# A change to a kernel

A Trainium2 kernel in Tile. Each change is traced through the code before it is run; then its result is given, and at the end why.

## The inputs

From the reference program:

~~~python
kernel_name = 'mk_cond_resid_d1_seqx_r2_855ae6'
def setup_inputs(seed: int=0):
    np.random.seed(seed)
    _w = jnp.asarray
    def _rec_inputs():
        import jax
        import jax.numpy as jnp
        _rk = jax.random.key(seed)
        x = -0.000125 + 0.9999 * jax.random.normal(jax.random.fold_in(_rk, 1), (8, 512, 1024), jnp.float32)
        _lenS = 512 - jax.random.randint(jax.random.fold_in(_rk, 7), (8,), 0, max(1, 512 // 4) + 1, jnp.int32)
        _lenS2 = 512 - jax.random.randint(jax.random.fold_in(_rk, 8), (8,), 0, max(1, 512 // 4) + 1, jnp.int32)
        cond_2048 = 7.82532e-05 + 0.0100527 * jax.random.normal(jax.random.fold_in(_rk, 11), (8, 1024), jnp.float32)
        return (x, cond_2048)
    x, cond_2048 = _rec_inputs()
    def _L0_cond_setup():
        import jax, jax.numpy as jnp
        import numpy as np
        NUM_BLOCKS = 8
        NUM_LAYERS = 4
        EPS = 1e-06
        key = jax.random.key(seed)
        ks = jax.random.split(key, 6)
        B, S, H = (4, 2048, 1024)
        inputs = jax.random.normal(ks[0], (B, S, H), dtype=jnp.float32)
        query_vectors = jax.random.normal(ks[1], (NUM_LAYERS, H), dtype=jnp.float32) * 0.01
        lim = float(np.sqrt(6.0 / (H + H)))
        Wk = jax.random.uniform(ks[2], (H, H), minval=-lim, maxval=lim, dtype=jnp.float32)
        Wo = jax.random.uniform(ks[3], (H, H), minval=-lim, maxval=lim, dtype=jnp.float32)
        rms_weight = jnp.ones((H,), dtype=jnp.float32)
        ln_gamma = jnp.ones((H,), dtype=jnp.float32)
        ln_beta = jnp.zeros((H,), dtype=jnp.float32)
        return {'inputs': inputs, 'layer_idx': 1, 'rms_weight': rms_weight, 'query_vectors': query_vectors, 'Wk': Wk, 'Wo': Wo, 'ln_gamma': ln_gamma, 'ln_beta': ln_beta}
    _L0_cond_all = _L0_cond_setup()
    _L0_cond_in = {k: v for k, v in _L0_cond_all.items() if k in ('rms_weight', 'Wk', 'Wo', 'ln_gamma', 'ln_beta')}
    del _L0_cond_all
    return {'x': x, 'cond_2048': cond_2048, 'L0_cond_rms_weight': _L0_cond_in['rms_weight'], 'L0_cond_Wk': _L0_cond_in['Wk'], 'L0_cond_Wo': _L0_cond_in['Wo'], 'L0_cond_ln_gamma': _L0_cond_in['ln_gamma'], 'L0_cond_ln_beta': _L0_cond_in['ln_beta']}
~~~

## The kernel

This version passes the check below. Parts that the changes do not touch are left out, as marked.

~~~python
from contextlib import ExitStack
import concourse.bass as bass
import concourse.tile as tile
from concourse import mybir
from concourse.masks import make_identity
from concourse._compat import with_exitstack
F32 = mybir.dt.float32
AF = mybir.ActivationFunctionType
ALU = mybir.AluOpType
AX = mybir.AxisListType
P = 128
EPS = 1e-6
# ... lines 13 to 25 stand in the diff
        self.seen = {}
        self.slots = {}
        self.at = {}
    def add(self, eng, us, due, fn, reads=(), writes=(), claim=None, use=None, release=False, frees=None, mb=0.0):
        n = len(self.steps)
        deps = set()
        writes = tuple(writes) + ((("slot", use or claim[1]),) if use or claim else ())
        for k in reads:
            w, _ = self.seen.get(k, (None, []))
            if w is not None:
                deps.add(w)
        for k in writes:
            w, rs = self.seen.get(k, (None, []))
            if w is not None:
                deps.add(w)
            deps.update(rs)
        for k in reads:
            self.seen.setdefault(k, (None, []))[1].append(n)
        for k in writes:
            self.seen[k] = (n, [])
        deps.discard(n)
        self.steps.append(dict(
            n=n, eng=eng, us=us, due=due, fn=fn, deps=deps, mb=mb, claim=claim,
            release=(use or claim[1]) if release else None, frees=frees,
        ))
        return n
    def order(self):
        steps = self.steps
        left = [len(s["deps"]) for s in steps]
        users = [[] for _ in steps]
        for s in steps:
            for d in s["deps"]:
                users[d].append(s["n"])
        ready_at = [0.0] * len(steps)
        waiting = {}
        for s in steps:
            waiting.setdefault(s["eng"], set())
            if not left[s["n"]]:
                waiting[s["eng"]].add(s["n"])
        free = {e: 0.0 for e in waiting}
        wire = 0.0
        start = [None] * len(steps)
        done = [None] * len(steps)
        def earliest(n):
            t = ready_at[n]
            if steps[n]["claim"]:
                t = max(t, min(self.slots[steps[n]["claim"][0]].values(), default=1e9))
            return t
        for _ in steps:
            best = None
            for e, w in waiting.items():
                if not w:
                    continue
                when = {n: earliest(n) for n in w}
                t = max(free[e], min(when.values()))
                n = min((n for n in w if when[n] <= t + 1e-9), key=lambda n: (steps[n]["due"], n))
                if best is None or (t, n) < best[:2]:
                    best = (t, n, e)
            t, n, e = best
            assert t < 1e8, "no slot will come free"
            s = steps[n]
            waiting[e].discard(n)
            start[n] = t
# ... lines 89 to 95 stand in the diff
                have = self.slots[pool]
                i = min(have, key=lambda i: have[i])
                del have[i]
                self.at[name] = (pool, i)
            if s["release"]:
                pool, i = self.at[s["release"]]
                self.slots[pool][i] = done[n] + HOP_US
            if s["frees"]:
# ... lines 104 to 110 stand in the diff
                    waiting[steps[u]["eng"]].add(u)
        self.start, self.done = start, done
        return sorted(range(len(steps)), key=lambda n: (start[n], n))
@with_exitstack
def block_attn_resid_kernel(
    ctx: ExitStack,
    tc: tile.TileContext,
    x: bass.AP,
    cond: bass.AP,
    rms_w: bass.AP,
    wk: bass.AP,
    wo: bass.AP,
    gamma: bass.AP,
    beta: bass.AP,
    out: bass.AP,
):
    nc = tc.nc
    B, S, H = x.shape
    HC = H // P
    HALF = 512
    QU = H // 4
    assert sum(GROUPS) == B
    PE, DVE, ACT, POOL, SP = "PE", "DVE", "ACT", "POOL", "SP"
    sb = ctx.enter_context(tc.tile_pool(name="sb", bufs=1))
    ps = ctx.enter_context(tc.tile_pool(name="ps", bufs=1, space=bass.MemoryType.PSUM))
    ctx.enter_context(tc.manual_schedule())
    def alloc(name, shape, dtype=F32):
# ... lines 138 to 143 stand in the diff
    at = 0
    for n, g in enumerate(GROUPS):
        lo, hi = at * S, (at + g) * S
        groups.append(dict(
            n=n, g=g, rows=4 * g, tiles=4 * g // RT, first=4 * at, slot=[],
            x_v=xf[lo:hi].rearrange("(p t r) h -> t p r h", p=P, r=RT),
            out_v=of[lo:hi].rearrange("(p t r) h -> t p r h", p=P, r=RT),
        ))
        at += g
    sizes = sorted(set(GROUPS))
    xs = [alloc(f"x{s}", [P, RT, H]) for s in range(XSLOTS)]
# ... lines 155 to 187 stand in the diff
    junk3 = alloc("junk3", [P, 32], mybir.dt.bfloat16)
# ... lines 189 to 228 stand in the diff
    def keep(t, pattern, base, mult, key):
        pool(lambda: nc.gpsimd.affine_select(
            out=t, in_=t, pattern=pattern, compare_op=ALU.is_ge, fill=0.0, base=base, channel_multiplier=mult,
        ), [key])
    def spots(t, pattern, base, key, value=1.0):
        pool(lambda: nc.gpsimd.affine_select(
            out=t, in_=t, pattern=pattern, compare_op=ALU.not_equal, fill=value, base=base, channel_multiplier=1,
        ), [key])
    fill(ident, 0.0, "ident")
    spots(ident, [[-1, P]], 0, "ident")
    for g in sizes:
        n = 16 // g
        fill(blk[g], 1.0, f"blk{g}")
        keep(blk[g], [[-n, 32]], 0, 1, f"blk{g}")
        keep(blk[g], [[n, 32]], n - 1, -1, f"blk{g}")
    fill(ones, 1.0, "ones")
    fill(diag, 0.0, "diag")
# ... lines 246 to 259 stand in the diff
            v = pick[g][:, k, :].rearrange("p (r i m) -> p r i m", r=2, i=2)[:, :, :, 1 : 1 + g]
            fill(v, -1.0, f"pick{g}")
# ... lines 262 to 270 stand in the diff
        spots(v[:, :, :, :1], [[0, 2], [-2, 2], [-1, 1]], -k, "gpick", -1.0 / H)
        spots(v[:, :, :, 1:], [[0, 2], [-2, 2], [0, 31]], -4 - k, "gpick")
    for g in sizes:
        w = P // g
        fill(ind[g], 1.0, f"ind{g}")
# ... lines 276 to 287 stand in the diff
            for j in range(4):
                nc.tensor.matmul(
# ... lines 290 to 297 stand in the diff
                    nc.tensor.matmul(
# ... lines 299 to 326 stand in the diff
            for r in range(RT):
                for j in range(4):
                    nc.tensor.matmul(
                        bank(f"bs{n}")[32 * j : 32 * j + 32, :QU], blk[G["g"]], xs[G["slot"][t]][:, r, bass.ts(j, QU)],
                        start=(t == 0 and r == 0), stop=(t == G["tiles"] - 1 and r == RT - 1),
# ... lines 332 to 460 stand in the diff
        name = f"proj{G['n']}.1"
        add(ACT, 0.4, due, lambda: nc.scalar.activation(vw, bank(name)[:, :QU], AF.Identity, scale=wcol),
# ... lines 463 to 485 stand in the diff
        def go():
            for k in range(2):
# ... lines 488 to 567 stand in the diff
                nc.tensor.matmul(tp[t][:, h, :], square[:, :P], square[:, :HALF], start=True, stop=True)
        add(PE, 0.6, -50, go, reads=["square"], writes=[f"t{t}.0", f"t{t}.1"], frees=("t", t))
    G0 = groups[0]
    load_w(0, 0)
    for _ in range(G0["tiles"]):
        load_x(G0)
    for q in range(1, 4):
        load_w(0, q)
# ... lines 576 to 599 stand in the diff
            if rest:
                load_x(rest.pop(0))
    free_slots.extend(wslot[which, RT * q][0] for which in range(2) for q in range(4))
    fill_loads(len(free_slots))
    def attention(G):
        f = ROW_US * G["first"] - LEAD_US
        for t in range(G["tiles"]):
            block_sums(G, t, f)
        to_columns(G, f)
        project(G, 0, f, 2)
        softmax(G, f)
        project(G, 1, f + 1, 2)
# ... lines 612 to 634 stand in the diff
        plan.steps[n]["fn"]()
_INS = [
    "x", "cond_2048", "L0_cond_rms_weight", "L0_cond_Wk", "L0_cond_Wo", "L0_cond_ln_gamma", "L0_cond_ln_beta",
]
_OUTS = [((8, 512, 1024), "float32")]
def kernel(**inputs):
    import numpy as _np
    import concourse.bacc as _bacc
    import concourse.tile as _tile
    from concourse import mybir as _mybir
    from concourse.bass_utils import run_bass_kernel_spmd as _run
    nc = _bacc.Bacc("TRN2", target_bir_lowering=False, num_devices=1)
    arrays, args = {}, []
    for name in _INS:
# ... lines 649 to 659 left out
~~~

## The check

Each version is built for the chip and then run in the instruction-level simulator with its race detector on. The run must end, and the outputs must be finite and agree with the reference within bounds. A version can fail by a data race, a semaphore race, a deadlock, NaN or inf, wrong values, a read of memory that it has not written, or a refusal by the build. The simulator fills memory that was never written with NaN and refuses most reads of bytes that still belong to an earlier tile. Tile gives a tile its slot at its first write; tiles of one tag take their slots in the order in which the code first writes them, while other ready work may be reordered; a deadlock over slots is found when the kernel is built.

## Change 1, to the kernel above

~~~diff
--- before.py
+++ after.py
@@ -13,13 +13,18 @@
 LAYER = 1
 NBLK = 8
 RT = 2
-GROUPS = (1, 1, 2, 2, 2)
+GROUPS = (1, 1, 2, 4)
 XSLOTS = 13
 TSLOTS = 2
 BSLOTS = 4
-ROW_US = 2.4
-LEAD_US = 14.0
+UNIT = 4
+AHEAD = 6
+ROW_US = 2.6
+LEAD_US = 16.0
 HOP_US = 0.2
+DRAIN_US = 0.05
+MB_US = 2.57
+BY_VECTOR = ((0, 6), (1, 1), (1, 4), (1, 7))
 class Plan:
     def __init__(self):
         self.steps = []
@@ -89,7 +94,7 @@
             free[e] = t + s["us"]
             done[n] = free[e]
             if s["mb"]:
-                wire = max(wire, free[e] + 1.2) + s["mb"] * 2.57
+                wire = max(wire, free[e] + 1.2) + s["mb"] * MB_US
                 done[n] = wire + 1.0
             if s["claim"]:
                 pool, name = s["claim"]
@@ -104,7 +109,7 @@
                 pool, i = s["frees"]
                 self.slots[pool][i] = done[n] + HOP_US
             for u in users[n]:
-                hop = HOP_US if steps[u]["eng"] != e else 0.06
+                hop = HOP_US if steps[u]["eng"] != e else DRAIN_US
                 ready_at[u] = max(ready_at[u], done[n] + hop)
                 left[u] -= 1
                 if not left[u]:
@@ -138,6 +143,8 @@
         return sb.tile(shape, dtype, tag=name, name=name)
     def flat(t):
         return t.rearrange("p a b -> p (a b)")
+    plan = Plan()
+    add = plan.add
     xf = x.rearrange("b s h -> (b s) h")
     of = out.rearrange("b s h -> (b s) h")
     groups = []
@@ -155,33 +162,30 @@
     wT = [alloc("wkT", [P, HC, H]), alloc("woT", [P, HC, H])]
     tp = [ps.tile([P, 2, HALF], F32, tag=f"t{s}", name=f"t{s}") for s in range(TSLOTS)]
     bp = [ps.tile([P, HALF], F32, tag=f"b{s}", name=f"b{s}") for s in range(BSLOTS)]
-    plan = Plan()
-    add = plan.add
-    plan.slots = {"t": {}, "b": {0: 0.0, 1: 0.0}}
+    plan.slots = {"t": {}, "b": {s: 0.0 for s in range(BSLOTS)}}
     def bank(name):
         return bp[plan.at[name][1]]
     def wide(name):
-        return flat(tp[plan.at[name][1]])
+        return tp[plan.at[name][1]]
     ident = alloc("ident", [P, P])
     ones = alloc("ones", [P, P])
     diag = alloc("diag", [P, 32])
     gam = alloc("gam", [P, H])
     qw = alloc("qw", [P, QU])
+    cr = wT[1][0:4, 7, 0 : 2 * QU].rearrange("p (a k) -> p a k", a=2)
     gb = alloc("gb", [8, QU])
-    cr = wT[1][0:4, 7, 0 : 2 * QU].rearrange("p (a k) -> p a k", a=2)
     gpick = alloc("gpick", [8, 2, P])
     blk = {g: alloc(f"blk{g}", [P, 32]) for g in sizes}
-    spread = {g: alloc(f"spread{g}", [P, 4, P if g > 1 else 1]) for g in sizes}
-    spread0 = alloc("spread0", [P, 1])
-    pick0 = alloc("pick0", [P, 2, P])
+    spread = {g: alloc(f"spread{g}", [P, P if g > 1 else 1]) for g in sizes}
     pick = {g: alloc(f"pick{g}", [P, 2, P]) for g in sizes}
     ind = {g: alloc(f"ind{g}", [P, g]) for g in sizes}
-    NST = 3
-    stat = [alloc(f"stat{i}", [P, RT, 2, 32]) for i in range(NST)]
-    lts = [alloc(f"lt{i}", [P, P]) for i in range(NST)]
-    bss = alloc("bss", [P, QU])
-    blkT = [alloc(f"blkT{i}", [P, 2, 4, 32]) for i in range(2)]
+    pick0 = alloc("pick0", [P, P])
+    NST = 2
+    stat = [alloc(f"stat{i}", [P, UNIT, 2, 32]) for i in range(NST)]
+    lts = [alloc(f"lt{i}", [P, UNIT // RT, P]) for i in range(NST)]
+    blkT = [alloc(f"blkT{i}", [P, HC, 32]) for i in range(2)]
     vw = alloc("vw", [P, QU])
+    vw3 = alloc("vw3", [P, QU])
     pb = [alloc(f"pb{i}", [P, H]) for i in range(2)]
     tab = [alloc(f"tab{i}", [P, HALF]) for i in range(3)]
     junk2 = alloc("junk2", [P, QU], mybir.dt.bfloat16)
@@ -189,40 +193,51 @@
     square = alloc("square", [P, H], mybir.dt.bfloat16)
     sd = alloc("sd", [P, 2])
     sdd = alloc("sdd", [P, 2, 32])
-    cv, cs = alloc("cv", [P, 16]), alloc("cs", [P, 16])
-    mx, es, wcol = alloc("mx", [P, 2]), alloc("es", [P, 2]), alloc("wcol", [P, 1])
-    NU = 6
-    usum = [alloc(f"usum{i}", [P, RT]) for i in range(NU)]
-    ussq = [alloc(f"ussq{i}", [P, RT]) for i in range(NU)]
-    upow = [alloc(f"upow{i}", [P, 2, RT]) for i in range(NU)]
-    ustd = [t[:, 0, :] for t in upow]
-    urs = [t[:, 1, :] for t in upow]
-    expo = alloc("expo", [P, 2])
+    cv, cs, c0, ca = (alloc(n, [P, 32]) for n in ("cv", "cs", "c0", "ca"))
+    mx, es, wcol = alloc("mx", [P, 4]), alloc("es", [P, 4]), alloc("wcol", [P, 1])
+    eps_t = alloc("eps", [P, 1])
+    NU = 4
+    ussq, uv, ur0, ua, urs, ustd = (
+        [alloc(f"{n}{i}", [P, UNIT]) for i in range(NU)] for n in ("ussq", "uv", "ur0", "ua", "urs", "ustd")
+    )
     nc.scalar.preload_act_table_set("natural_log_exp_and_others")
-    turn = [0]
+    order_of_loads = [0]
     wslot = {}
     free_slots = list(range(XSLOTS))
-    def next_slot():
-        turn[0] += 1
-        return free_slots.pop(0)
+    def load_due():
+        order_of_loads[0] += 1
+        return -1000 + order_of_loads[0]
     def load_w(which, q):
-        s = next_slot()
-        src = (wk, wo)[which].rearrange("(e p) h -> e p h", p=P)
+        s = free_slots.pop(0)
+        w = (wk, wo)[which]
         for r in range(RT):
             e = RT * q + r
             wslot[which, e] = (s, r)
-            add(SP, 0.4, -1000 + turn[0], lambda s=s, r=r, e=e, src=src: nc.sync.dma_start(out=xs[s][:, r, :], in_=src[e]),
-                writes=[f"x{s}.{r}"], mb=0.5)
+            due = load_due()
+            if (which, e) in BY_VECTOR:
+                for a in range(4):
+                    dst = xs[s][32 * a : 32 * a + 32, r, :].rearrange("k (b h) -> k b h", b=4)
+                    src = w[P * e : P * e + P, QU * a : QU * a + QU].rearrange("(b k) h -> k b h", k=32)
+                    add(SP, 0.15, due, lambda dst=dst, src=src: nc.sync.dma_start(out=dst, in_=src),
+                        writes=[f"x{s}.{r}.{a}"], mb=0.125)
+            else:
+                add(SP, 0.4, due, lambda s=s, r=r, e=e, w=w: nc.sync.dma_start(
+                    out=xs[s][:, r, :], in_=w[P * e : P * e + P, :]),
+                    writes=[f"x{s}.{r}.{a}" for a in range(4)], mb=0.5)
+    def x_keys(s, r):
+        return [f"x{s}.{r}.{a}" for a in range(4)]
     def load_x(G):
-        s = next_slot()
+        s = free_slots.pop(0)
         t = len(G["slot"])
         G["slot"].append(s)
-        add(SP, 0.4, -1000 + turn[0], lambda: nc.sync.dma_start(out=xs[s], in_=G["x_v"][t]),
-            writes=[f"x{s}.{r}" for r in range(RT)], mb=1.0)
-    for t, src in ((cr[:, 0, :], cond[LAYER]), (cr[:, 1, :], rms_w), (gb[0:4, :], gamma), (gb[4:8, :], beta)):
+        add(SP, 0.4, load_due(), lambda: nc.sync.dma_start(out=xs[s], in_=G["x_v"][t]),
+            writes=x_keys(s, 0) + x_keys(s, 1), mb=1.0)
+    for t, src, key in (
+        (cr[:, 0, :], cond[LAYER], "cr"), (cr[:, 1, :], rms_w, "cr"), (gb[0:4, :], gamma, "gb"), (gb[4:8, :], beta, "gb")
+    ):
         add(ACT, 0.1, -1000, lambda t=t, src=src: nc.scalar.dma_start(out=t, in_=src.rearrange("(j k) -> j k", j=4)),
-            writes=["cr" if t is not None and src is not gamma and src is not beta else "gb"], mb=0.004)
-    def pool(fn, writes, reads=(), us=0.2):
+            writes=[key], mb=0.004)
+    def pool(fn, writes, reads=(), us=0.25):
         add(POOL, us, -900, fn, reads=reads, writes=writes)
     def fill(t, v, key):
         pool(lambda: nc.gpsimd.memset(t, v), [key])
@@ -246,14 +261,16 @@
     for j in range(4):
         spots(diag, [[-1, 32]], -32 * j, "diag")
     for g in sizes:
-        fill(spread[g], 1.0, f"spread{g}")
+        fill(spread[g], 0.0, f"spread{g}")
         w = P // g if g > 1 else 1
-        v = spread[g].rearrange("p j (b i) -> p j b i", b=g)
-        keep(v, [[-32, 4], [-8, g], [0, w]], 0, 1, f"spread{g}")
-        keep(v, [[32, 4], [8, g], [0, w]], 7, -1, f"spread{g}")
-    pool(lambda: nc.gpsimd.tensor_copy(spread0, spread[1][:, 0, :]), ["spread0"], ["spread1"])
-    for j in range(1, 4):
-        pool(lambda j=j: nc.gpsimd.tensor_tensor(spread0, spread0, spread[1][:, j, :], ALU.add), ["spread0"], ["spread1"])
+        v = spread[g].rearrange("p (b i) -> p b i", b=g)
+        for j in range(4):
+            def row(j=j, v=v, w=w, g=g):
+                nc.gpsimd.memset(v[32 * j : 32 * j + 32], 1.0)
+            pool(row, [f"spread{g}"])
+        for j in range(4):
+            keep(v[32 * j : 32 * j + 32], [[-8, g], [0, w]], 0, 1, f"spread{g}")
+            keep(v[32 * j : 32 * j + 32], [[8, g], [0, w]], 7, -1, f"spread{g}")
     for g in sizes:
         fill(pick[g], 0.0, f"pick{g}")
         for k in range(2):
@@ -262,9 +279,9 @@
             keep(v, [[0, 2], [-64, 2], [-8, g]], -32 * k, 1, f"pick{g}")
             keep(v, [[0, 2], [64, 2], [8, g]], 32 * k + 7, -1, f"pick{g}")
     fill(pick0, 0.0, "pick0")
-    for i in range(2):
-        v = pick0[:, i, :].rearrange("p (r i m) -> p r i m", r=2, i=2)[:, :, i, 1]
-        pool(lambda v=v: nc.gpsimd.tensor_scalar(v, spread0.to_broadcast([P, 2]), -1.0, None, ALU.mult), ["pick0"], ["spread0"])
+    pool(lambda: nc.gpsimd.tensor_scalar(
+        pick0.rearrange("p (r i m) -> p r i m", r=2, i=2)[:, :, 1, 1], spread[1].to_broadcast([P, 2]), -1.0, None, ALU.mult),
+        ["pick0"], ["spread1"])
     fill(gpick, 0.0, "gpick")
     for k in range(2):
         v = gpick[:, k, :].rearrange("p (r i m) -> p r i m", r=2, i=2)
@@ -276,12 +293,10 @@
         keep(ind[g], [[-w, g]], 0, 1, f"ind{g}")
         keep(ind[g], [[w, g]], w - 1, -1, f"ind{g}")
     fill(square, 0.0, "square")
-    fill(expo[:, 0:1], 0.5, "expo")
-    fill(expo[:, 1:2], -0.5, "expo")
+    fill(eps_t, EPS, "eps")
     for i in range(NST):
         fill(stat[i], 0.0, f"stat{i}")
     def vectors():
-        W1 = [f"w1.{e}.1" for e in range(4)]
         add(DVE, 0.4, -500, lambda: nc.vector.tensor_tensor(cr[:, 0, :], cr[:, 0, :], cr[:, 1, :], ALU.mult),
             reads=["cr"], writes=["cr"])
         def spread_q():
@@ -290,8 +305,9 @@
                     bank("qw")[32 * j : 32 * j + 32, :QU], ident[0:4, j : j + 1].to_broadcast([4, 32]), cr[:, 0, :],
                     start=True, stop=True, tile_position=(0, 32 * j),
                 )
-        add(PE, 0.5, -500, spread_q, reads=["cr", "ident"], writes=W1, claim=("b", "qw"))
+        add(PE, 0.5, -500, spread_q, reads=["cr", "ident"], writes=[f"w1.{e}.1" for e in range(4)], claim=("b", "qw"))
         add(ACT, 0.4, -500, lambda: nc.scalar.copy(qw, bank("qw")[:, :QU]), writes=["qw"], use="qw", release=True)
+    def gamma_rows(due):
         for i in range(2):
             def go(i=i):
                 for j in range(2):
@@ -299,28 +315,37 @@
                         bank(f"gam{i}")[:, j * QU : (j + 1) * QU],
                         ident[0:8, 2 * i + j : 2 * i + j + 1].to_broadcast([8, P]), gb, start=True, stop=True,
                     )
-            add(PE, 0.5, -300, go, reads=["gb", "ident"], claim=("b", f"gam{i}"))
-            add(ACT, 0.62, -300, lambda i=i: nc.scalar.copy(gam[:, i * HALF : (i + 1) * HALF], bank(f"gam{i}")),
+            add(PE, 1.0, due, go, reads=["gb", "ident"], claim=("b", f"gam{i}"))
+            add(ACT, 0.62, due, lambda i=i: nc.scalar.copy(gam[:, i * HALF : (i + 1) * HALF], bank(f"gam{i}")),
                 writes=[f"gam.{i}"], use=f"gam{i}", release=True)
     tturn = [0]
     def transpose_w(which, e, due):
         s, r = wslot[which, e]
+        if (which, e) in BY_VECTOR:
+            for b in range(4):
+                def go(b=b):
+                    nc.vector.transpose(
+                        wT[which][:, :, P * e + 32 * b : P * e + 32 * b + 32],
+                        xs[s][:, r, QU * b : QU * b + QU].rearrange("p (h c) -> p c h", c=HC),
+                    )
+                add(DVE, 0.33, due, go, reads=x_keys(s, r), writes=[f"w{which}.{e}.{i}" for i in range(2)])
+            return
         for i in range(2):
-            n = tturn[0] % 4
+            n = tturn[0] % (2 * TSLOTS)
             tturn[0] += 1
-            bank, key = tp[n // 2][:, n % 2, :], f"t{n // 2}.{n % 2}"
-            def go(i=i, bank=bank):
+            half, key = tp[n // 2][:, n % 2, :], f"t{n // 2}.{n % 2}"
+            def go(i=i, half=half):
                 for c in range(4):
-                    nc.tensor.transpose(bank[:, bass.ts(c, P)], xs[s][:, r, bass.ts(4 * i + c, P)], ident)
-            add(PE, 0.5, due, go, reads=[f"x{s}.{r}", "ident"], writes=[key])
-            def copy(i=i, bank=bank):
+                    nc.tensor.transpose(half[:, bass.ts(c, P)], xs[s][:, r, 4 * i + c :: HC], ident)
+            add(PE, 0.57, due, go, reads=x_keys(s, r) + ["ident"], writes=[key])
+            def copy(i=i, half=half):
                 dst = wT[which][:, 4 * i : 4 * i + 4, e * P : (e + 1) * P]
-                src = bank.rearrange("p (c k) -> p c k", c=4)
+                src = half.rearrange("p (c k) -> p c k", c=4)
                 if i:
                     nc.vector.tensor_copy(dst, src)
                 else:
                     nc.scalar.copy(dst, src)
-            add(DVE if i else ACT, 0.62, due, copy, writes=[f"w{which}.{e}.{i}", key])
+            add(DVE if i else ACT, 0.69 if i else 0.62, due, copy, writes=[f"w{which}.{e}.{i}", key])
     def block_sums(G, t, due):
         n = G["n"]
         def go():
@@ -332,129 +357,119 @@
                     )
         s = G["slot"][t]
         last = G["slot"][-1]
-        add(PE, 1.0, due, go, reads=[f"x{s}.0", f"x{s}.1", f"blk{G['g']}"] + ([f"x{last}.0"] if n > 1 else []),
+        add(PE, 1.05, due, go, reads=x_keys(s, 0) + x_keys(s, 1) + [f"blk{G['g']}"] + (x_keys(last, 0) if n > 1 else []),
             claim=None if t else ("b", f"bs{n}"), use=f"bs{n}" if t else None)
     def to_columns(G, due):
         n = G["n"]
         b = blkT[n % 2]
-        add(ACT, 0.4, due, lambda: nc.scalar.copy(bss, bank(f"bs{n}")[:, :QU]), writes=["bss"], use=f"bs{n}", release=True)
-        def go():
-            for c in range(2):
-                nc.tensor.transpose(bank(f"pblk{n}")[:, c * P : c * P + P], bss[:, bass.ts(c, P)], ident)
-        add(PE, 0.35, due, go, reads=["bss", "ident"], claim=("b", f"pblk{n}"))
-        add(DVE, 0.42, due, lambda: nc.vector.tensor_copy(
-            b.rearrange("p c j m -> p (c j m)"), bank(f"pblk{n}")[:, :QU]),
-            writes=[f"blkT{n % 2}"], use=f"pblk{n}", release=True)
-    def project(G, which, due, pair):
+        add(DVE, 0.42, due, lambda: nc.vector.transpose(
+            b, bank(f"bs{n}")[:, :QU].rearrange("p (h c) -> p c h", c=HC)),
+            writes=[f"blkT{n % 2}"], use=f"bs{n}", release=True)
+    def w_keys(which, es, c0, c1):
+        return [f"w{which}.{e}.{i}" for e in es for i in range(2) if 4 * i < c1 and 4 * i + 4 > c0]
+    def project(G, which, due, pair, quarters=4):
         n = G["n"]
         b = blkT[n % 2]
         name = f"proj{n}.{which}"
         for c0 in range(0, HC, pair):
             def go(c0=c0):
                 for c in range(c0, c0 + pair):
-                    for j in range(4):
+                    for j in range(quarters):
                         nc.tensor.matmul(
-                            bank(name)[32 * j : 32 * j + 32, :QU], b[:, c % 2, c // 2, :],
+                            bank(name)[32 * j : 32 * j + 32, :QU], b[:, c, :],
                             wT[which][:, c, bass.ts(j, QU)], start=(c == 0), stop=(c == HC - 1),
                         )
-            add(PE, 0.28 * pair, due, go, reads=[f"blkT{n % 2}"] + [
-                f"w{which}.{e}.{i}" for e in range(8) for i in {c // 4 for c in range(c0, c0 + pair)}
-            ] + ([f"sums{n}"] if which else []),
+            add(PE, 0.28 * pair, due, go,
+                reads=[f"blkT{n % 2}"] + w_keys(which, range(2 * quarters), c0, c0 + pair)
+                + ([f"sums{n}"] if which and n else []),
                 claim=None if c0 else ("b", name), use=name if c0 else None)
-    def project_part(G, which, e, due):
-        b = blkT[G["n"] % 2]
-        o = bp[2 + e // 4][:, (e % 4) * P : (e % 4 + 1) * P]
+    def project_part(G, e, due):
+        n = G["n"]
+        b = blkT[n % 2]
+        at = (e % 2) * P
         for h in range(2):
             def go(h=h):
                 for q in range(4):
                     c = 4 * h + q
                     nc.tensor.matmul(
-                        o[32 * q : 32 * q + 32, :], b[:, c % 2, c // 2, :],
-                        wT[which][:, c, e * P : (e + 1) * P], start=(h == 0), stop=(h == 1),
+                        bank("last")[32 * q : 32 * q + 32, at : at + P], b[:, c, :],
+                        wT[1][:, c, e * P : (e + 1) * P], start=(h == 0), stop=(h == 1),
                     )
-            add(PE, 0.22, due, go, reads=[f"blkT{G['n'] % 2}", f"w{which}.{e}.{h}"], writes=[f"t2.{e // 4}"])
-    def join_keys(G, due):
-        n = G["n"]
-        for i in range(2):
-            def copy(i=i):
-                o = pb[0][:, i * HALF : (i + 1) * HALF]
-                if i:
-                    nc.vector.tensor_copy(o, bp[2 + i])
-                else:
-                    nc.scalar.copy(o, bp[2 + i])
-            add(DVE if i else ACT, 0.62, due, copy, writes=[f"pb0.{i}", f"t2.{i}"])
-        def go():
-            for j in range(4):
+            first = e % 2 == 0 and h == 0
+            add(PE, 0.36, due, go, reads=[f"blkT{n % 2}"] + w_keys(1, [e], 4 * h, 4 * h + 4),
+                claim=("b", "last") if first else None, use=None if first else "last")
+    def first_p(G, due):
+        name = f"proj{G['n']}.1"
+        add(ACT, 0.4, due, lambda: nc.scalar.activation(
+            vw[0:96, :], bank(name)[0:96, :QU], AF.Identity, scale=wcol[0:96, :]),
+            reads=["wcol"], writes=["vw"], use=name, release=True)
+        add(ACT, 0.4, due, lambda: nc.scalar.activation(vw3, bank("last")[:, :QU], AF.Identity, scale=wcol),
+            reads=["wcol"], writes=["vw3"], use="last", release=True)
+        for j in range(4):
+            key = f"t{j // 2}.{j % 2}"
+            o = tp[j // 2][:, j % 2, :QU]
+            lo = slice(32 * j, 32 * j + 32) if j < 3 else slice(0, P)
+            k = 32 if j < 3 else P
+            def go(o=o, lo=lo, k=k, j=j):
                 nc.tensor.matmul(
-                    bank(f"proj{n}.0")[32 * j : 32 * j + 32, :QU], diag, pb[0][:, bass.ts(j, QU)], start=True, stop=True,
+                    o, spread[1][lo, :].to_broadcast([k, P]), (vw if j < 3 else vw3)[lo, :], start=True, stop=True
                 )
-        add(PE, 0.45, due, go, reads=["pb0.0", "pb0.1", "diag"], claim=("b", f"proj{n}.0"))
-    def first_p(G, due):
-        vp = pb[1]
-        for j in range(4):
-            s = slice(j * QU, (j + 1) * QU)
-            add(ACT, 0.4, due, lambda j=j, s=s: nc.scalar.activation(
-                vp[:, s], bp[2 + j // 2][:, (j % 2) * QU : (j % 2 + 1) * QU], AF.Identity, scale=wcol),
-                reads=["wcol"], writes=[f"pb1.{j // 2}.{j % 2}", f"t2.{j // 2}"], frees=("b", 2 + j // 2) if j % 2 else None)
-        for j in range(4):
-            s = slice(j * QU, (j + 1) * QU)
-            key = f"t{j // 2}.{j % 2}"
-            bank = tp[j // 2][:, j % 2, :QU]
-            add(PE, 0.27, due, lambda s=s, bank=bank: nc.tensor.matmul(
-                bank, spread0.to_broadcast([P, P]), vp[:, s], start=True, stop=True),
-                reads=[f"pb1.{j // 2}.{j % 2}", "spread0"], writes=[key])
+            add(PE, 0.6, due, go, reads=["vw" if j < 3 else "vw3", "spread1"], writes=[key])
+            dst = pb[0][:, bass.ts(j, QU)]
             if j % 2:
-                add(DVE, 0.42, due, lambda s=s, bank=bank: nc.vector.tensor_copy(pb[0][:, s], bank),
-                    writes=[f"pb0.{j // 2}", key])
+                add(DVE, 0.42, due, lambda dst=dst, o=o: nc.vector.tensor_copy(dst, o), writes=[f"pb0.{j}", key])
             else:
-                add(ACT, 0.4, due, lambda s=s, bank=bank: nc.scalar.copy(pb[0][:, s], bank),
-                    writes=[f"pb0.{j // 2}", key])
+                add(ACT, 0.4, due, lambda dst=dst, o=o: nc.scalar.copy(dst, o), writes=[f"pb0.{j}", key])
         def go():
             for k in range(2):
-                o = tp[0][:, 0, k * QU : (k + 1) * QU]
-                for i in range(2):
-                    nc.tensor.matmul(
-                        o, pick0[:, i, :], vp[:, i * HALF + k * QU : i * HALF + (k + 1) * QU], start=(i == 0), stop=False
-                    )
+                o = bank("tab0")[:, k * QU : (k + 1) * QU]
+                nc.tensor.matmul(o, pick[1][0:96, k, :], vw[0:96, :], start=True, stop=False)
+                if k:
+                    nc.tensor.matmul(o, pick0, vw3, start=False, stop=False)
                 nc.tensor.matmul(o, gpick[:, k, :], gb, start=False, stop=True)
-        V = [f"pb1.{j // 2}.{j % 2}" for j in range(4)]
-        add(PE, 1.5, due + 5, go, reads=V + ["pick0", "gpick", "gb"], writes=["pb1.0", "pb1.1", "t0.0"])
-        add(ACT, 0.62, due + 5, lambda: nc.scalar.copy(tab[0], tp[0][:, 0, :]), writes=["tab0", "t0.0"])
+        add(PE, 2.5, due + 5, go, reads=["vw", "vw3", "pick1", "pick0", "gpick", "gb"], claim=("b", "tab0"))
+        add(ACT, 0.62, due + 5, lambda: nc.scalar.copy(tab[0], bank("tab0")), writes=["tab0"], use="tab0", release=True)
+    def inverse_root(eng, v, r0, a, r, keys, due):
+        kv, k0, ka, kr = keys
+        add(ACT, 0.25, due, lambda: nc.scalar.activation(r0, v, AF.Ln), reads=[kv], writes=[k0])
+        add(ACT, 0.25, due, lambda: nc.scalar.activation(r0, r0, AF.Exp, scale=-0.5), writes=[k0])
+        add(DVE, 0.17, due, lambda: nc.vector.tensor_tensor(a, r0, r0, ALU.mult), reads=[k0], writes=[ka])
+        add(DVE, 0.17, due, lambda: nc.vector.scalar_tensor_tensor(a, a, -0.5, v, ALU.mult, ALU.mult),
+            reads=[kv], writes=[ka])
+        add(DVE, 0.17, due, lambda: nc.vector.scalar_tensor_tensor(r, a, 1.5, r0, ALU.add, ALU.mult),
+            reads=[k0, ka], writes=[kr])
     def softmax(G, due):
-        g = G["g"]
+        n, g = G["n"], G["g"]
         NB = NBLK * g
-        n = G["n"]
         keys = f"proj{n}.0"
-        d = lambda: due
-        add(ACT, 0.55, d(), lambda: nc.scalar.activation(square[:, :QU], bank(keys)[:, :QU], AF.Square, accum_out=sd[:, 0:1]),
-            writes=["sd0"], use=keys)
-        add(DVE, 0.5, d(), lambda: nc.vector.scalar_tensor_tensor(
+        add(ACT, 0.55, due, lambda: nc.scalar.activation(
+            square[:, :QU], bank(keys)[:, :QU], AF.Square, accum_out=sd[:, 0:1]), writes=["sd0"], use=keys)
+        add(DVE, 0.5, due, lambda: nc.vector.scalar_tensor_tensor(
             junk2, bank(keys)[:, :QU], 1.0, qw, ALU.mult, ALU.mult, accum_out=sd[:, 1:2]),
             reads=["qw"], writes=["sd1"], use=keys, release=True)
-        add(DVE, 0.2, d(), lambda: nc.vector.tensor_tensor(
+        add(DVE, 0.2, due, lambda: nc.vector.tensor_tensor(
             sdd, diag.unsqueeze(1).to_broadcast([P, 2, 32]), sd.unsqueeze(2).to_broadcast([P, 2, 32]), ALU.mult),
             reads=["sd0", "sd1", "diag"], writes=["sdd"])
         pc = f"sums{n}"
-        add(PE, 0.25, d(), lambda: nc.tensor.matmul(bank(pc)[:, :64], ones, flat(sdd), start=True, stop=True),
+        add(PE, 0.35, due, lambda: nc.tensor.matmul(bank(pc)[:, :64], ones, flat(sdd), start=True, stop=True),
             reads=["sdd", "ones"], claim=("b", pc))
-        v, sc = cv[:, :NB], cs[:, :NB]
-        add(DVE, 0.18, d(), lambda: nc.vector.tensor_scalar(v, bank(pc)[:, :NB], 1.0 / H, EPS, ALU.mult, ALU.add),
+        v, sc, r0, a = cv[:, :NB], cs[:, :NB], c0[:, :NB], ca[:, :NB]
+        add(DVE, 0.18, due, lambda: nc.vector.tensor_scalar(v, bank(pc)[:, :NB], 1.0 / H, EPS, ALU.mult, ALU.add),
             writes=["cv"], use=pc)
-        add(DVE, 0.18, d(), lambda: nc.vector.tensor_copy(sc, bank(pc)[:, 32 : 32 + NB]),
+        add(DVE, 0.18, due, lambda: nc.vector.tensor_copy(sc, bank(pc)[:, 32 : 32 + NB]),
             writes=["cs", pc], use=pc, release=True)
-        add(POOL, 0.25, d(), lambda: nc.gpsimd.tensor_tensor(
-            v, v, expo[:, 1:2].to_broadcast([P, NB]), ALU.pow), reads=["expo"], writes=["cv"])
-        add(DVE, 0.18, d(), lambda: nc.vector.tensor_tensor(sc, sc, v, ALU.mult), reads=["cv"], writes=["cs"])
+        inverse_root(None, v, r0, a, a, ("cv", "c0", "ca", "ca"), due)
+        add(DVE, 0.18, due, lambda: nc.vector.tensor_tensor(sc, sc, a, ALU.mult), reads=["ca"], writes=["cs"])
         by = sc.rearrange("p (b n) -> p b n", n=NBLK)
-        add(DVE, 0.18, d(), lambda: nc.vector.tensor_reduce(mx[:, :g], by, AX.X, ALU.max), reads=["cs"], writes=["mx"])
-        add(DVE, 0.18, d(), lambda: nc.vector.tensor_tensor(
+        add(DVE, 0.18, due, lambda: nc.vector.tensor_reduce(mx[:, :g], by, AX.X, ALU.max), reads=["cs"], writes=["mx"])
+        add(DVE, 0.18, due, lambda: nc.vector.tensor_tensor(
             by, by, mx[:, :g].unsqueeze(2).to_broadcast([P, g, NBLK]), ALU.subtract), reads=["mx"], writes=["cs"])
-        add(ACT, 0.28, d(), lambda: nc.scalar.activation(sc, sc, AF.Exp), writes=["cs"])
-        add(DVE, 0.18, d(), lambda: nc.vector.tensor_reduce(es[:, :g], by, AX.X, ALU.add), reads=["cs"], writes=["es"])
-        add(DVE, 0.18, d(), lambda: nc.vector.reciprocal(es[:, :g], es[:, :g]), writes=["es"])
-        add(DVE, 0.18, d(), lambda: nc.vector.tensor_tensor(
+        add(ACT, 0.28, due, lambda: nc.scalar.activation(sc, sc, AF.Exp), writes=["cs"])
+        add(DVE, 0.18, due, lambda: nc.vector.tensor_reduce(es[:, :g], by, AX.X, ALU.add), reads=["cs"], writes=["es"])
+        add(DVE, 0.18, due, lambda: nc.vector.reciprocal(es[:, :g], es[:, :g]), writes=["es"])
+        add(DVE, 0.18, due, lambda: nc.vector.tensor_tensor(
             by, by, es[:, :g].unsqueeze(2).to_broadcast([P, g, NBLK]), ALU.mult), reads=["es"], writes=["cs"])
-        add(DVE, 0.2, d(), lambda: nc.vector.scalar_tensor_tensor(
+        add(DVE, 0.22, due, lambda: nc.vector.scalar_tensor_tensor(
             junk3[:, :NB], sc, 1.0, diag[:, :NB], ALU.mult, ALU.mult, accum_out=wcol),
             reads=["cs", "diag"], writes=["wcol"])
     def weigh(G, due):
@@ -463,23 +478,25 @@
             reads=["wcol"], writes=["vw"], use=name, release=True)
     def spread_out(G, due):
         n, g = G["n"], G["g"]
+        names = [f"p{n}.{i}" for i in range(2)]
         for i in range(2):
-            name = f"p{n}.{i}"
-            def go(i=i, name=name):
+            def go(i=i):
                 for j in (2 * i, 2 * i + 1):
-                    w = spread[g][:, j, :]
+                    lo = slice(32 * j, 32 * j + 32)
+                    w = spread[g][lo, :]
                     nc.tensor.matmul(
-                        bank(name)[:, (j % 2) * QU : (j % 2 + 1) * QU], w if g > 1 else w.to_broadcast([P, P]), vw,
-                        start=True, stop=True,
+                        bank(names[i])[:, (j % 2) * QU : (j % 2 + 1) * QU], w if g > 1 else w.to_broadcast([32, P]), vw[lo, :],
+                        start=True, stop=True, tile_position=(32 * j, 0),
                     )
-            add(PE, 0.6, due, go, reads=["vw", f"spread{g}"], claim=("b", name))
-            def copy(i=i, name=name):
+            add(PE, 0.9, due, go, reads=["vw", f"spread{g}"], claim=("b", names[i]))
+            def copy(i=i):
                 o = pb[n % 2][:, i * HALF : (i + 1) * HALF]
                 if i:
-                    nc.vector.tensor_copy(o, bank(name))
+                    nc.vector.tensor_copy(o, bank(names[i]))
                 else:
-                    nc.scalar.copy(o, bank(name))
-            add(DVE if i else ACT, 0.62, due, copy, writes=[f"pb{n % 2}.{i}"], use=name, release=True)
+                    nc.scalar.copy(o, bank(names[i]))
+            add(DVE if i else ACT, 0.65, due, copy, writes=[f"pb{n % 2}.{2 * i}", f"pb{n % 2}.{2 * i + 1}"],
+                use=names[i], release=True)
     def table(G, due):
         n, g = G["n"], G["g"]
         name = f"tab{n}"
@@ -488,80 +505,89 @@
                 o = bank(name)[:, k * QU : (k + 1) * QU]
                 nc.tensor.matmul(o, pick[g][:, k, :], vw, start=True, stop=False)
                 nc.tensor.matmul(o, gpick[:, k, :], gb, start=False, stop=True)
-        add(PE, 1.1, due, go, reads=["vw", f"pick{g}", "gpick", "gb"], claim=("b", name))
-        add(ACT, 0.6, due, lambda: nc.scalar.copy(tab[n % 3], bank(name)), writes=[f"tab{n % 3}"], use=name, release=True)
+        add(PE, 2.0, due, go, reads=["vw", f"pick{g}", "gpick", "gb"], claim=("b", name))
+        add(ACT, 0.62, due, lambda: nc.scalar.copy(tab[n % 3], bank(name)), writes=[f"tab{n % 3}"], use=name, release=True)
     place = [(G, r) for G in groups for r in range(G["rows"])]
     NR = len(place)
     def x_row(k):
         G, r = place[k]
         return xs[G["slot"][r // RT]][:, r % RT, :]
-    def x_key(k):
+    def xk(k):
         G, r = place[k]
-        return f"x{G['slot'][r // RT]}.{r % RT}"
+        return x_keys(G["slot"][r // RT], r % RT)
     def moments(k):
         G, _ = place[k]
-        u, r = (k // RT) % NU, k % RT
+        q, r = divmod(k, UNIT)
+        u, i = q % NU, q % NST
         n = G["n"] % 2
         due = ROW_US * k
-        add(DVE, 1.18, due, lambda: nc.vector.scalar_tensor_tensor(
-            x_row(k), x_row(k), 1.0, pb[n], ALU.mult, ALU.add, accum_out=usum[u][:, r : r + 1]),
-            reads=[f"pb{n}.0", f"pb{n}.1"], writes=[x_key(k), f"usum{u}.{r}"])
+        total = stat[i][:, r, 0, 0:1]
+        add(DVE, 1.22, due, lambda: nc.vector.scalar_tensor_tensor(
+            x_row(k), x_row(k), 1.0, pb[n], ALU.mult, ALU.add, accum_out=total),
+            reads=[f"pb{n}.{j}" for j in range(4)], writes=xk(k) + [f"stat{i}.{r}"])
         add(ACT, 1.28, due + 0.5, lambda: nc.scalar.activation(
-            square, x_row(k), AF.Square, bias=usum[u][:, r : r + 1], scale=-float(H), accum_out=ussq[u][:, r : r + 1]),
-            reads=[x_key(k), f"usum{u}.{r}"], writes=[f"ussq{u}.{r}"])
+            square, x_row(k), AF.Square, bias=total, scale=-float(H), accum_out=ussq[u][:, r : r + 1]),
+            reads=xk(k) + [f"stat{i}.{r}"], writes=[f"ussq{u}.{r}"])
     def unit(q):
-        G, _ = place[RT * q]
+        G, _ = place[UNIT * q]
         g = G["g"]
         u, i = q % NU, q % NST
-        due = ROW_US * RT * q + 1.0
+        due = ROW_US * UNIT * q + 1.0
         st, lt = stat[i], lts[i]
-        add(POOL, 0.2, due, lambda: nc.gpsimd.tensor_copy(
-            st[:, :, :, 0], usum[u].unsqueeze(2).to_broadcast([P, RT, 2])),
-            reads=[f"usum{u}.0", f"usum{u}.1"], writes=[f"stat{i}"])
-        add(POOL, 0.2, due, lambda: nc.gpsimd.tensor_scalar(ussq[u], ussq[u], 1.0 / H**3, EPS, ALU.mult, ALU.add),
-            writes=[f"ussq{u}.0", f"ussq{u}.1"])
-        add(POOL, 0.25, due, lambda: nc.gpsimd.tensor_tensor(
-            upow[u], ussq[u].unsqueeze(1).to_broadcast([P, 2, RT]), expo.unsqueeze(2).to_broadcast([P, 2, RT]), ALU.pow),
-            reads=[f"ussq{u}.0", f"ussq{u}.1", "expo"], writes=[f"upow{u}"])
-        add(POOL, 0.25, due, lambda: nc.gpsimd.tensor_tensor(
-            st[:, :, :, 1 : 1 + g], ustd[u].unsqueeze(2).unsqueeze(3).to_broadcast([P, RT, 2, g]),
-            ind[g].unsqueeze(1).unsqueeze(2).to_broadcast([P, RT, 2, g]), ALU.mult),
-            reads=[f"upow{u}", f"ind{g}"], writes=[f"stat{i}"])
+        S4 = [f"stat{i}.{r}" for r in range(UNIT)]
+        Q4 = [f"ussq{u}.{r}" for r in range(UNIT)]
+        add(POOL, 0.8, due, lambda: nc.gpsimd.tensor_copy(st[:, :, 1, 0:1], st[:, :, 0, 0:1]),
+            reads=S4, writes=[f"stat{i}.sum"])
+        add(DVE, 0.17, due, lambda: nc.vector.tensor_scalar(uv[u], ussq[u], 1.0 / H**3, EPS, ALU.mult, ALU.add),
+            reads=Q4, writes=[f"uv{u}"])
+        inverse_root(None, uv[u], ur0[u], ua[u], urs[u], (f"uv{u}", f"ur0{u}", f"ua{u}", f"urs{u}"), due)
+        add(DVE, 0.17, due, lambda: nc.vector.tensor_tensor(ustd[u], uv[u], urs[u], ALU.mult),
+            reads=[f"uv{u}", f"urs{u}"], writes=[f"ustd{u}"])
+        add(DVE, 0.2, due, lambda: nc.vector.tensor_tensor(
+            st[:, :, :, 1 : 1 + g], ustd[u].unsqueeze(2).unsqueeze(3).to_broadcast([P, UNIT, 2, g]),
+            ind[g].unsqueeze(1).unsqueeze(2).to_broadcast([P, UNIT, 2, g]), ALU.mult),
+            reads=[f"ustd{u}", f"ind{g}"], writes=[f"stat{i}.std"])
         name = f"st{q}"
-        add(PE, 0.25, due, lambda: nc.tensor.transpose(bank(name)[:, :P], st.rearrange("p r i k -> p (r i k)"), ident),
-            reads=[f"stat{i}", "ident"], claim=("b", name))
-        add(ACT, 0.27, due, lambda: nc.scalar.copy(lt, bank(name)[:, :P]), writes=[f"lt{i}"], use=name, release=True)
+        L = UNIT // RT
+        def go():
+            for h in range(L):
+                nc.tensor.transpose(
+                    bank(name)[:, bass.ts(h, P)], st[:, RT * h : RT * h + RT].rearrange("p r i k -> p (r i k)"), ident
+                )
+        add(PE, 0.25 * L, due, go, reads=S4 + [f"stat{i}.sum", f"stat{i}.std", "ident"], claim=("b", name))
+        add(ACT, 0.2 + 0.09 * L, due, lambda: nc.scalar.copy(flat(lt), bank(name)[:, : L * P]),
+            writes=[f"lt{i}"], use=name, release=True)
     def result(k):
         G, row = place[k]
         g = G["g"]
-        q, r = divmod(k, RT)
+        q, r = divmod(k, UNIT)
         u, i = q % NU, q % NST
         due = ROW_US * k + 1.5
         name = f"row{k}"
-        add(DVE, 1.18, due, lambda: nc.vector.scalar_tensor_tensor(
-            wide(name), gam, ustd[u][:, r : r + 1], x_row(k), ALU.add, ALU.mult),
-            reads=["gam.0", "gam.1", f"upow{u}", x_key(k)], claim=("t", name))
+        add(DVE, 1.2, due, lambda: nc.vector.scalar_tensor_tensor(
+            flat(wide(name)), gam, ustd[u][:, r : r + 1], x_row(k), ALU.add, ALU.mult),
+            reads=["gam.0", "gam.1", f"ustd{u}"] + xk(k), claim=("t", name))
         def go():
             for h in range(2):
-                lo = 32 * (2 * r + h)
+                lo = 32 * (2 * (r % RT) + h)
                 nc.tensor.matmul(
-                    wide(name)[:, h * HALF : (h + 1) * HALF], lts[i][lo : lo + 1 + g, :],
+                    wide(name)[:, h, :], lts[i][lo : lo + 1 + g, r // RT, :],
                     tab[G["n"] % 3][lo : lo + 1 + g, :], start=False, stop=True, skip_group_check=True,
                 )
-        add(PE, 0.7, due, go, reads=[f"lt{i}", f"tab{G['n'] % 3}"], use=name)
-        add(ACT, 1.1, due, lambda: nc.scalar.activation(
-            x_row(k), wide(name), AF.Identity, scale=urs[u][:, r : r + 1]),
-            reads=[f"upow{u}"], writes=[x_key(k)], use=name, release=True)
+        add(PE, 1.1, due, go, reads=[f"lt{i}", f"tab{G['n'] % 3}"], use=name)
+        add(ACT, 1.08, due, lambda: nc.scalar.activation(
+            x_row(k), flat(wide(name)), AF.Identity, scale=urs[u][:, r : r + 1]),
+            reads=[f"urs{u}"], writes=xk(k), use=name, release=True)
     def store(k):
         G, row = place[k]
         t, s = row // RT, G["slot"][row // RT]
         if k >= NR - RT:
             r = row % RT
             add(SP, 0.4, ROW_US * k, lambda: nc.sync.dma_start(out=G["out_v"][t][:, r, :], in_=xs[s][:, r, :]),
-                reads=[f"x{s}.{r}"], mb=0.5)
+                reads=x_keys(s, r), mb=0.5)
         elif row % RT == RT - 1:
             add(SP, 0.4, ROW_US * k, lambda: nc.sync.dma_start(out=G["out_v"][t], in_=xs[s]),
-                reads=[f"x{s}.0", f"x{s}.1"], mb=1.0)
+                reads=x_keys(s, 0) + x_keys(s, 1), mb=1.0)
     def set_bits(t):
         def go():
             for h in range(2):
@@ -576,24 +602,23 @@
     for q in range(4):
         load_w(1, q)
     rest = [G for G in groups[1:] for _ in range(G["tiles"])]
-    late = []
     vectors()
-    for e in range(2):
-        transpose_w(0, e, -400 + e)
     for t in range(G0["tiles"]):
         block_sums(G0, t, -390 + t)
     to_columns(G0, -380)
     for e in range(8):
-        if e >= 2:
-            transpose_w(0, e, -370 + e)
-        project_part(G0, 0, e, -370 + e)
-    join_keys(G0, -361)
+        transpose_w(0, e, -400 + e)
+    project(G0, 0, -380, 4)
     softmax(G0, -360)
     for e in range(8):
         transpose_w(1, e, -350 + e)
-        project_part(G0, 1, e, -350 + e)
+        if e == 5:
+            project(G0, 1, -345, 4, 3)
+    for e in (6, 7):
+        project_part(G0, e, -341)
     first_p(G0, -340)
-    for t in (1, 0):
+    gamma_rows(-200)
+    for t in range(TSLOTS):
         set_bits(t)
     def fill_loads(tiles):
         for _ in range(tiles):
@@ -612,23 +637,23 @@
         weigh(G, f)
         spread_out(G, f)
         table(G, f)
-    attention(groups[1])
-    ahead = 4
-    for k in range(NR + ahead):
+    ahead_of = [1]
+    def attend_next(k):
+        n = ahead_of[0]
+        if n < len(groups) and len(groups[n]["slot"]) == groups[n]["tiles"] and k >= groups[n - 1]["first"]:
+            attention(groups[n])
+            ahead_of[0] += 1
+    for k in range(NR + AHEAD):
+        attend_next(k)
         if k < NR:
-            G, r = place[k]
-            if r == 0 and G["n"] and G["n"] + 1 < len(groups):
-                while len(groups[G["n"] + 1]["slot"]) < groups[G["n"] + 1]["tiles"]:
-                    fill_loads(1)
-                attention(groups[G["n"] + 1])
             moments(k)
-            if k % RT == RT - 1:
-                unit(k // RT)
-        if k >= ahead:
-            result(k - ahead)
-            store(k - ahead)
-            if (k - ahead) % RT == RT - 1:
-                G, row = place[k - ahead]
+            if k % UNIT == UNIT - 1:
+                unit(k // UNIT)
+        if k >= AHEAD:
+            result(k - AHEAD)
+            store(k - AHEAD)
+            if (k - AHEAD) % RT == RT - 1:
+                G, row = place[k - AHEAD]
                 free_slots.append(G["slot"][row // RT])
                 fill_loads(1)
     for n in plan.order():
~~~

### Trace

1. Hunks in order.
- Constants: `GROUPS = (1, 1, 2, 4)`, `UNIT = 4`, `AHEAD = 6`, `BY_VECTOR`; planner timings.
- `plan` moves up; all four `bp` banks start in pool "b"; `wide` is unflattened.
- Allocations: `spread[g]` becomes `[P, P or 1]`, `pick0` `[P, P]`, `stat` `[P, 4, 2, 32]` twice, `blkT` `[P, 8, 32]`; new `vw3`, `c0`, `ca`, `eps_t`; `bss`, `usum`, `expo` go.
- `load_w`: four quadrant DMAs for `BY_VECTOR` rows; keys `x{s}.{r}.{a}`.
- `spread`, `pick0` built anew; `gamma_rows` split off.
- `transpose_w`: VectorE path; TensorE path reads `4 * i + c :: HC`.
- `to_columns`: VectorE transpose out of PSUM.
- `project`, `project_part`, `first_p` rewritten; `join_keys` removed; `inverse_root` replaces `pow`.
- `spread_out`: row-tiled matmuls with `tile_position=(32 * j, 0)`.
- `moments`, `unit`, `result`: units of four rows; `store`: new keys.
- Main order: `attend_next`.

2. Weight layout. TensorE path: chunk c, partition p holds h = 8p + c. VectorE path: the DMA puts `w[128e + 32b + k, 256a + h]` at partition 32a+k, column 256b+h. The view `p (h c) -> p c h` gives element [32a+k, c, h'] = column 256a + 8h' + c. The Trainium skill (VectorE: DVE Perf Modes) says this transpose turns 32×32 blocks separately, so partition 32a+h' receives h = 8(32a+h') + c. Both paths agree. The SBUF side of each DMA steps partitions in dim 0 only, with 1 KiB runs.

3. `to_columns`. Bank `bs` holds quarter j of block m at partition 32j+m. After the block transpose, `b[32j+h', c, m]` is h = 256j + 8h' + c = 8p + c, matching step 2. For g = 4, `blk[4]` has n = 4: p = 0..127 maps to blocks 0..31, all 32 columns, and NB = 32 fits `cv`; `mx`, `es` are `[P, 4]`. Whether the builder accepts a PSUM source with a strided view for this transpose, the Trainium skill does not say; it stays an open build risk.

4. `cr` lies in `wT[1][0:4, 7, 0:512]`, that is e = 0..3, key i = 1. `spread_q` still writes `w1.{e}.1` for e in 0..3, and both transpose paths write that key, (1, 1) included. The overwrite follows the read.

5. `spread[g]`. Each quadrant slice keeps p − 8b ≥ 0 and 7 − p + 8b ≥ 0. This is right if `channel_multiplier` counts from the slice's first partition. If it counts absolute partitions, quadrants 1 to 3 come out zero and values go wrong. The Trainium skill does not say which; the trace proceeds on the relative reading, and a wrong value would only show at the end.

6. Group 0, second projection. `project(G0, 1, -345, 4, 3)` writes partitions 0..95 from e = 0..5, traced after `transpose_w(1, 5)`. `project_part` for e = 6: h = 0 has `start=True` on each quadrant at columns 0..127, and h = 1 adds. For e = 7 `start=True` clears the bits again at columns 128..255. All four steps write `("slot", "last")`, so they are issued e6h0, e6h1, e7h0, e7h1; group 6 is finished before its bits are cleared. `vw3` reads columns 0..255, all written. `vw[0:96]` is the only part read in `first_p`.

7. `first_p` matmuls. j = 0, 1 go to `tp[0][:, 0]` and `tp[0][:, 1]`; j = 2, 3 to `tp[1]`. A `[P, 2, 512]` fp32 tile is 4 KiB, so each half is its own 2 KiB bank: four row positions, four banks. In `tab0`, `pick[1][0:96]` and `pick0` both start at partition 0, the same row position.

8. `spread_out`, first trip (G = groups[1], n = 1, g = 1). i = 0 claims `p1.0` and `go` issues:
- j = 0: out `bank[:, 0:256]`, weights `spread[1][0:32]` broadcast to `[32, P]`, `vw[0:32]`, tile (0, 0).
- j = 1: out `bank[:, 256:512]`, weights `spread[1][32:64]`, `vw[32:64]`, tile (32, 0).

i = 1 does the same with tiles (64, 0) and (96, 0) in `p1.1`. Each `bp` tile is `[P, 512]` fp32, 2048 bytes, one bank. M = 128, so both matmuls cover all four quadrants.

9. Does anything separate the j = 0 and j = 1 writes? They are consecutive instructions of one `add(PE, 0.9, ...)` step, both reading `vw` and `spread`, with disjoint output columns, so no data edge joins them. Tile gives two TensorE instructions on one bank queue order only, which does not suffice across row tiles. The Trainium skill (PSUM — Partial Sum Buffer) states that different row tiles cannot use one bank at once, that software must synchronise them, and that such a pair was measured to raise the collision error; different addresses in one bank and quadrant still collide. Matmuls finishing in program order does not stop row tiles overlapping in time. The old lines used `spread[g][:, j, :]` with all 128 rows, one row tile, and that protection leaves with them. This is a bank conflict on every schedule, for groups 1, 2 and 3.

10. `moments` and `unit`. `total = stat[i][:, r, 0, 0:1]`, NST = 2. Unit q ends at k = 4q+3. `moments` of unit q+2 rewrites `stat{i}.{r}` after the transposes of unit q read `S4`. `lts[i]` is rewritten by `unit(q+2)` at k = 4q+11; the last `result` of unit q, row 4q+3, is traced at k = 4q+9. The first `result(4q)` is traced at 4q+6, after `unit(q)`. Groups have 4, 4, 8, 16 rows, so no unit spans two groups. g never falls, so old `1 : 1 + g` columns are overwritten; `lo + 1 + g` stays within 32.

11. `inverse_root`: a = r0², then −0.5·a·v, then (a + 1.5)·r0, one Newton step. v ≥ EPS, so `Ln` is finite; `Ln` and `Exp` share the preloaded set. `eps_t` is filled and no printed line reads it.

12. Load slots. 13 slots: 8 for weights, 2 for G0, 3 left, then 8 more: 11 loads from `rest` of 2 + 4 + 8 = 14 tiles, so group 3 has 5. `attention(1)` is traced at k = 0, `attention(2)` at k = 4. Tiles are freed at k = 7, 9, 11, so group 3 is full and `attention(3)` is traced at k = 12, before row 16. `pb[0]` readers (k = 0..3) precede its rewrite at k = 4; `pb[1]` readers (4..7) precede k = 12. `tab[0]` is last read by `result(3)` at k = 9, before k = 12.

13. Bank claims in pool "b". `proj0.1` and `last` are held together until `wcol` exists. The projection waits on no `sums` key for n = 0, but that takes two of four banks and `last` needs the late Wo loads, which leaves room for `sums0`. PSUM stays at 4 + 4 = 8 banks. SBUF growth is offset in part by the smaller `spread` and the removed `bss`.

14. Weighing. The certain fault is step 9: two row tiles writing one bank with no wait, first met in `attention(groups[1])`. Ranked below as merely possible: a build refusal of the transpose in step 3 or of this same matmul pair, which would come earlier, and wrong values from step 5, which would come later. The forecast is a PSUM bank conflict reported as a data race.

Verdict before the run: it fails with a data race (chance of passing: 17 in 100).

### Result

The version failed with a data race.

~~~text
PsumBankConflict: PSUM bank conflict (core 0): PE WRITE(b1_81) and the earlier PE WRITE(b1_81) both use PSUM bank 5, partitions 0-31, and nothing orders them: the earlier instruction is PE instruction #356 and engine PE is only synchronized with PE instructions through #329. PSUM collision: two Tensor Engine matmuls from different row tiles (stationary operands at SBUF partitions 0 and 32, tiling mode 32x128) write the same PSUM bank quadrant (partitions 0-127 and 0-127) without ordering. The PE array runs different row tiles of one tiling mode concurrently; on trn2 this is NRT error 1004 (PSUM_COLLISION) at 4 or more fp32 columns per matmul and silently wrong sums at 1-2 columns.
Prior Instruction I-782 :  PE Matmult wait:S[Activation_49]>=38 out=[dt.float32@b1_81_set:[[512, 128], [1, 256]]] in=[dt.float32@vw_110_set:[[256, 32], [1, 256]], dt.float32@spread1_94_set:[[1, 32], [0, 128]]] start_tensor_calc=True stop_tensor_calc=True tile_size=(32, 128) tile_position=(0, 0) 
Current Instruction I-783 :  PE Matmult out=[dt.float32@b1_81_set+256:[[512, 128], [1, 256]]] in=[dt.float32@vw_110_set+8192:[[256, 32], [1, 256]], dt.float32@spread1_94_set+32:[[1, 32], [0, 128]]] start_tensor_calc=True stop_tensor_calc=True tile_size=(32, 128) tile_position=(32, 0)  update:S[PE_49]+=2
~~~

## Trying a fix

Step 9 found this fault: matmuls I-782 and I-783, at tile positions (0, 0) and (32, 0), write bank 5 unordered. A repair can give each row tile its own bank or put a wait between them. Claiming a bank per quarter keeps the 32-row weights; no other printed pair slips.

~~~diff
--- before.py
+++ after.py
@@ -479,23 +479,22 @@
     def spread_out(G, due):
         n, g = G["n"], G["g"]
-        names = [f"p{n}.{i}" for i in range(2)]
-        for i in range(2):
-            def go(i=i):
-                for j in (2 * i, 2 * i + 1):
-                    lo = slice(32 * j, 32 * j + 32)
-                    w = spread[g][lo, :]
-                    nc.tensor.matmul(
-                        bank(names[i])[:, (j % 2) * QU : (j % 2 + 1) * QU], w if g > 1 else w.to_broadcast([32, P]), vw[lo, :],
-                        start=True, stop=True, tile_position=(32 * j, 0),
-                    )
-            add(PE, 0.9, due, go, reads=["vw", f"spread{g}"], claim=("b", names[i]))
-            def copy(i=i):
-                o = pb[n % 2][:, i * HALF : (i + 1) * HALF]
-                if i:
-                    nc.vector.tensor_copy(o, bank(names[i]))
+        names = [f"p{n}.{j}" for j in range(4)]
+        for j in range(4):
+            def go(j=j):
+                lo = slice(32 * j, 32 * j + 32)
+                w = spread[g][lo, :]
+                nc.tensor.matmul(
+                    bank(names[j])[:, :QU], w if g > 1 else w.to_broadcast([32, P]), vw[lo, :],
+                    start=True, stop=True, tile_position=(32 * j, 0),
+                )
+            add(PE, 0.45, due, go, reads=["vw", f"spread{g}"], claim=("b", names[j]))
+            def copy(j=j):
+                o = pb[n % 2][:, bass.ts(j, QU)]
+                if j % 2:
+                    nc.vector.tensor_copy(o, bank(names[j])[:, :QU])
                 else:
-                    nc.scalar.copy(o, bank(names[i]))
-            add(DVE if i else ACT, 0.65, due, copy, writes=[f"pb{n % 2}.{2 * i}", f"pb{n % 2}.{2 * i + 1}"],
-                use=names[i], release=True)
+                    nc.scalar.copy(o, bank(names[j])[:, :QU])
+            add(DVE if j % 2 else ACT, 0.42, due, copy, writes=[f"pb{n % 2}.{j}"],
+                use=names[j], release=True)
     def table(G, due):
         n, g = G["n"], G["g"]
~~~

Each quarter now claims its own bank, and a bank changes row tile only after a copy on ACT or DVE has read it, so a wait separates the writes. PSUM and SBUF totals stay the same. Four short claims replace two in a pool of four banks; each copy depends only on its matmul and then frees the bank, so a planner deadlock is unlikely. Wrong values from the partition counting in the `spread` masks remain the main hidden risk. Chance of passing: 79 in 100.

The patched version passed the check.

The run confirms that separate banks per quarter clear the conflict and that the planner finds slots for four claims; the patched version was not run on a chip. The patch cures the fault and keeps the 32-row tiles; it makes four bank claims and four 256-column copies in place of two claims and two 512-column copies. "a bank changes row tile only after a copy" is too wide: `set_bits` writes each `t` bank from partition 0, and `result` then writes the second half from partition 32 or 96 after only a DVE write, with no copy between. "each copy depends only on its matmul" is false for groups 2 and 3: the copy writes `pb{n % 2}.{j}`, so the planner also makes it wait for the `moments` steps of group n - 2 that read that key.

## Why change 1 failed

The deciding rule comes from the message and the Trainium skill (PSUM — Partial Sum Buffer): different row tiles of one tiling mode may not write one bank and quadrant at once, and software must order them. Before the change, `spread[g][:, j, :]` over all 128 rows kept both matmuls of a bank in a single row tile.

A chip would be harmed: by that page, 256 columns per matmul raises error 1004 (not run on a chip).

The trace in hindsight. The forecast was right, by the right cause. Steps 8 and 9 decided it. One count in step 7 is false: "four row positions". For j = 3, `lo` is `slice(0, P)`, so that matmul uses all 128 rows from partition 0, and the row positions are 0, 32, 64 and 0. The four banks are still distinct, so the step's conclusion holds. The bound in step 10, "`lo + 1 + g` stays within 32", is false as written: `lo` reaches 96, so the sum reaches 101 for g = 4. What holds is that the `1 + g` rows, at most 5, stay inside the 32-row strip that starts at `lo`.

The run reached the simulator, so the build accepted the PSUM-source transpose of step 3 and this matmul pair. Step 5 rested on a guess; the patched version keeps the same `keep` arguments on quadrant slices and passed, which supports the relative reading in the simulator only. Step 2 assumed builder behaviour for the strided transpose view, and the correct values of the patched version support it. The trace named no second certain fault, and the passing run showed none.

To carry over. When a change slices matmul operands to 32 or 64 partitions so that the row tile position varies, list the PSUM bank of each such matmul. Two different row tiles of one tiling mode writing one bank and quadrant need a wait, an explicit drain or separate banks, even at disjoint columns.
